# A change to a kernel

A Trainium2 kernel in raw Bass. Each change is traced through the code before it is run; then its result is given, and at the end why.

## The inputs

The reference program's inputs, by name, type and shape:

~~~text
L0_attn_x: float32 [16, 256, 128]
L0_attn_w_attn: float32 [128, 384]
L0_attn_b_attn: float32 [384]
L0_attn_w_proj: float32 [128, 128]
L0_attn_b_proj: float32 [128]
L0_ffn_router_w: float32 [128, 8]
L0_ffn_router_b: float32 [8]
L0_ffn_w1: float32 [8, 128, 1024]
L0_ffn_b1: float32 [8, 1024]
L0_ffn_w2: float32 [8, 512, 128]
L0_ffn_b2: float32 [8, 128]
L1_attn_Wq: float32 [128, 128]
L1_attn_Wk: float32 [128, 128]
L1_attn_Wv: float32 [128, 128]
L1_attn_Wo: float32 [128, 128]
L1_attn_gn_weight: float32 [128]
L1_attn_gn_bias: float32 [128]
L1_ffn_wqkv: float32 [2, 128, 1536]
L1_ffn_q_scale: float32 [2, 64]
L1_ffn_k_scale: float32 [2, 64]
L1_ffn_wo: float32 [2, 512, 128]
L1_ffn_ln_g: float32 [2, 128]
L1_ffn_ln_b: float32 [2, 128]
L1_ffn_w1: float32 [2, 128, 682]
L1_ffn_b1: float32 [2, 682]
L1_ffn_w2: float32 [2, 341, 128]
L1_ffn_b2: float32 [2, 128]
~~~

## The kernel

This version passes the check below. Parts that the changes do not touch are left out, as marked.

~~~python
import numpy as np
from contextlib import ExitStack
from dataclasses import dataclass
from typing import Callable
import concourse.bass as bass
from concourse import mybir
F32 = mybir.dt.float32
BF16 = mybir.dt.bfloat16
ACT = mybir.ActivationFunctionType
ALU = mybir.AluOpType
AX = mybir.AxisListType
P = 128
B, T = 16, 256
N = B * T
MASKED = -1e30
LH, LD, WIN = 8, 64, 64
CH = LH // 2
BAND = 256
EPS = 1e-5
# ... lines 20 to 26 left out
def rounds(eng, first, count, tail, body):
    for i in range(first):
        body(i)
    with eng.Fori(first, count) as i:
        body(i)
    for i in range(count, count + tail):
        body(i)
# ... lines 34 to 66 left out
def runs(u, total):
    return not isinstance(u, int) or 0 <= u < total
def is_first(u):
    return isinstance(u, int) and u == 0
def at_least(u, n):
    return not isinstance(u, int) or u >= n
def local_attention(nc, g, sem, room, layer, prev, turn=0, load_table=True):
    U = B * CH
    S0, B0, H0 = turn * U, turn * B, turn * 16 * B
    wq, wo, tab = g.l1_wqkv[layer], g.l1_wo[layer], g.l1_tab[layer]
    qk_ps, ss_ps, v_ps, ol, z_ps = g.bank[0], g.bank[1], g.bank[2][:, 0:T], g.bank[2][:, T:2 * T], g.bank[7][:, 0:T]
    s_ps, pt_ps = (g.bank[3], g.bank[4]), (g.bank[5], g.bank[6])
    sq, t1, t2, tS, t3, lnn, qk, v, hT = (room[x] for x in ("sq", "t1", "t2", "tS", "t3", "lnn", "qk", "v", "hT"))
    nm, ls, rl, pr, pt, oT = (room[x] for x in ("nm", "ls", "rl", "pr", "pt", "oT"))
    h_zero, proj_ready, sq_ready = sem("h_zero"), sem("proj_ready"), sem("sq_ready")
    h_there = [sem(f"h_there{k}") for k in range(2)]
    shuffled, ts_ready, summed, ss_ready, ln_ready = sem("shuffled"), sem("ts_ready"), sem("summed"), sem("ss_ready"), sem("ln_ready")
    rn_ready, qk_ready, s_ready, nm_ready, p_ready = sem("rn_ready"), sem("qk_ready"), sem("s_ready"), sem("nm_ready"), sem("p_ready")
    rl_ready, normed, pt_ready, pt_low, pt_high = sem("rl_ready"), sem("normed"), sem("pt_ready"), sem("pt_low"), sem("pt_high")
    vp_ready, v_ready, ol_ready, o_ready, wo_ready, z_ready = sem("vp_ready"), sem("v_ready"), sem("ol_ready"), sem("o_ready"), sem("wo_ready"), sem("z_ready")
    masked = sem("masked")
    mm = nc.tensor.matmul
    def tokens(x, b):
        return x[:, ds(b * T, T)] if not isinstance(b, int) else x[:, b * T:(b + 1) * T]
# ... lines 91 to 103 left out
    def tensor(pe):
        def body(i):
            for s, b, k, j in steps(i):
# ... lines 107 to 119 left out
                if runs(u, U):
                    c, of = (j - 1) % CH, k if j else 1 - k
# ... lines 122 to 188 left out
    def gpsimd(pool):
        def body(i):
# ... lines 191 to 209 left out
    def scalar(act):
        if load_table:
            act.preload_act_table_set(LN_EXP)
        def body(i):
            for s, b, k, j in steps(i):
                u = s - 3
                if runs(u, U):
# ... lines 217 to 219 left out
                    for h in range(2):
                        for t in range(2):
                            ins = act.activation(pr[:, (j - 3) % 2, h, t * P:(t + 1) * P], s_ps[h][:, t * P:(t + 1) * P], ACT.Exp,
                                                 bias=nm[:, (j - 3) % 2, h, t:t + 1], accum_out=ls[:, (j - 3) % 2, h, t:t + 1])
# ... lines 224 to 253 left out
    def vector(dve):
        band = g.band_q.unsqueeze(1).to_broadcast([P, 2, BAND])
        def body(i):
            for s, b, k, j in steps(i):
# ... lines 258 to 299 left out
                if runs(u, U):
# ... lines 301 to 303 left out
                    dve.tensor_copy(oT[:, j % 2, :], ol).then_inc(o_ready, 1)
# ... lines 305 to 307 left out
    def free(eng, bank):
        last = (shuffled, qk_ready, o_ready, p_ready, p_ready, pt_low, pt_high, z_ready)
        eng.wait_ge(last[bank], B0 + B if bank == 7 else S0 + U)
# ... lines 311 to 314 left out
def constants():
# ... lines 316 to 320 left out
    f["tiny"] = np.tile(np.array([1e-18, 10 * np.log(2.0), EPS, 0], np.float32), (P, 1))
# ... lines 322 to 324 left out
    half = np.arange(0, LD, 2, dtype=np.float32)
# ... lines 326 to 329 left out
    sc = base[None] ** power[:, None].astype(np.float64)
# ... lines 331 to 367 left out
def layer_norm(nc, g, sem, room, src, dst, center, mean, shift=False, gain=None, bias=None, load=None, prev=None, load_table=True, turn=0, shifted=0, gained=0, feed=None, banks=((0, 1, 2, 3), (4, 5)), early=None):
    W = 2 * T
    U = N // W
    NB, VB = len(banks[0]), len(banks[1])
    early = {} if early is None else early
# ... lines 373 to 375 left out
    sq, lnv, rstd = (room[x] for x in ("norm_sq", "norm_lnv", "norm_rstd"))
    h_zero, h_low, h_ready, c_ready, sq_ready = sem("h_zero"), sem("h_low"), sem("h_ready"), sem("c_ready"), sem("sq_ready")
    var_ready, ln_ready, r_ready, normed_ready, done = sem("var_ready"), sem("ln_ready"), sem("r_ready"), sem("normed_ready"), sem("done")
# ... lines 379 to 389 left out
    def gpsimd(pool):
        if shift:
            pool.memset(dst[64:P, :].rearrange("p (b t) -> p b t", t=T)[:, :, 0:1], 0.0).then_inc(h_zero, 1)
            for s in range(U):
# ... lines 394 to 398 left out
                if s == 0:
                    pool.wait_ge(h_zero, shifted + 1)
# ... lines 401 to 403 left out
    def tensor(pe):
        if feed is not None:
            feed.tensor(pe, 0)
        for s in range(U + 1):
            if feed is not None and s + 1 < U:
                feed.tensor(pe, s + 1)
            if s < U:
# ... lines 411 to 421 left out
                nc.tensor.matmul(cb[s % NB], center, part(dst if shift else src, s), start=True, stop=True).then_inc(c_ready, 1)
            u = s - 1
            if u >= 0:
                pe.wait_ge(sq_ready, S0 + u + 1)
                if u < VB and prev is not None:
                    prev.free(pe, banks[1][u])
                if u >= VB:
                    pe.wait_ge(ln_ready, S0 + u - VB + 1)
                nc.tensor.matmul(vb[u % VB], mean, sq[:, u % 4, :], start=True, stop=True).then_inc(var_ready, 1)
            meanwhile("tensor", pe, s)
    def scalar(act):
        if load_table:
            act.preload_act_table_set(LN_EXP)
        for s in range(U + LAG):
            u = s - LAG
            if u >= 0:
                act.wait_ge(var_ready, S0 + u + 1)
                if u >= 2:
                    act.wait_ge(r_ready, S0 + u - 1)
                act.activation(lnv[:, u % 2, :], vb[u % VB], ACT.Ln, bias=g.tiny[:, 2:3]).then_inc(ln_ready, 1)
            if s < U:
                act.wait_ge(c_ready, S0 + s + 1)
                if s >= 4:
                    act.wait_ge(var_ready, S0 + s - 3)
                act.activation(sq[:, s % 4, :], cb[s % NB], ACT.Square).then_inc(sq_ready, 1)
            if u >= 0:
                act.wait_ge(ln_ready, S0 + u + 1)
                if u >= 4:
                    act.wait_ge(normed_ready, S0 + u - 3)
                act.activation(rstd[:, u % 4, :], lnv[:, u % 2, :], ACT.Exp, scale=-0.5).then_inc(r_ready, 1)
            meanwhile("scalar", act, s)
    def vector(dve):
# ... lines 454 to 456 left out
        for u in range(U):
            if feed is not None and u + FED < U:
                feed.vector(dve, u + FED)
            dve.wait_ge(r_ready, S0 + u + 1)
            dve.tensor_tensor(part(dst, u), cb[u % NB], rstd[:, u % 4, :], ALU.mult).then_inc(normed_ready, 1)
            if gain is not None:
                dve.wait_ge(normed_ready, S0 + u + 1)
                dve.tensor_scalar(part(dst, u), part(dst, u), gain, bias, ALU.mult, ALU.add).then_inc(done, 1)
            meanwhile("vector", dve, u)
    def there(eng, s):
        eng.wait_ge(*((normed_ready, S0 + s + 1) if gain is None else (done, G0 + s + 1)))
    def free(eng, bank):
        if bank in banks[0]:
            last = max(u for u in range(U) if banks[0][u % NB] == bank)
            eng.wait_ge(normed_ready, S0 + last + 1)
        elif bank in banks[1]:
            last = max(u for u in range(U) if banks[1][u % VB] == bank)
            eng.wait_ge(ln_ready, S0 + last + 1)
# ... lines 475 to 479 left out
def gated_ffn(nc, g, sem, room, layer, last, prev, turn=0):
    W = 2 * T
# ... lines 482 to 486 left out
    up_ready, gl_ready, y_ready, down_ready, z_ready, x_ready = (sem(x) for x in ("up_ready", "gl_ready", "y_ready", "down_ready", "z_ready", "x_ready"))
# ... lines 488 to 491 left out
    def tensor(pe):
        def body(i):
            for j in range(2):
                s = 2 * i + j
                if runs(s, U):
                    prev.there(pe, s)
                    for c, (c0, n) in enumerate(HCH):
# ... lines 499 to 503 left out
                        for half in range(2):
                            ins = nc.tensor.matmul(g.bank[up_bank[c][half]][0:n], w1[:, half * HID + c0:half * HID + c0 + n], part(g.hn, s), start=True, stop=True)
                        ins.then_inc(up_ready, 1)
                u = s - 1
                if runs(u, U):
                    pe.wait_ge(y_ready, NC * S0 + NC * (u + 1))
                    if isinstance(u, int) and 0 <= u < 2:
# ... lines 511 to 516 left out
        rounds(pe, 2, U // 2, 1, body)
    def scalar(act):
        def body(i):
            for j in range(2):
                s = 2 * i + j
                if runs(s, U):
                    for c, (c0, n) in enumerate(HCH):
                        act.wait_ge(up_ready, NC * S0 + NC * s + c + 1)
                        act.activation(gl[0:n, c, :], g.bank[up_bank[c][1]][0:n], ACT.Gelu, bias=b1[0:n, NC + c:NC + c + 1]).then_inc(gl_ready, 1)
        rounds(act, 1, U // 2, 0, body)
    def vector(dve):
        def body(i):
            for j in range(2):
                s = 2 * i + j
                if runs(s, U):
                    for c, (c0, n) in enumerate(HCH):
# ... lines 533 to 535 left out
                        dve.scalar_tensor_tensor(y[0:n, j, c, :], g.bank[up_bank[c][0]][0:n], b1[0:n, c:c + 1], gl[0:n, c, :], ALU.add, ALU.mult).then_inc(y_ready, 1)
                u = s - 1
                if runs(u, U):
                    dve.wait_ge(down_ready, S0 + u + 1)
                    dve.scalar_tensor_tensor(part(g.z, u), g.bank[down_bank[1 - j]], b2, part(g.z, u), ALU.add, ALU.add).then_inc(z_ready, 1)
                    if last:
                        dve.wait_ge(z_ready, S0 + u + 1)
                        dve.scalar_tensor_tensor(part(g.x, u), part(g.z, u), 0.5, part(g.x, u), ALU.mult, ALU.add).then_inc(x_ready, 1)
        rounds(dve, 2, U // 2, 1, body)
    def there(eng, s):
        eng.wait_ge(*((x_ready, turn // 2 * U + s + 1) if last else (z_ready, S0 + s + 1)))
    def free(eng, bank):
        if bank in down_bank:
# ... lines 549 to 552 left out
def carve(space, shapes, at=0):
    room = {}
    for name, dims in shapes.items():
        n = int(np.prod(dims))
        axes = "abcd"[:len(dims)]
        room[name] = space[:, at:at + n].rearrange(f"p ({' '.join(axes)}) -> p {' '.join(axes)}", **dict(zip(axes, dims)))
        at += n
    return room, at
def store(nc, g, x_out, stored, prev):
    W = 2 * T
# ... lines 563 to 565 left out
            sp.dma_start(x_out[:, s * W:(s + 1) * W], g.x[:, s * W:(s + 1) * W]).then_inc(stored, 16)
        sp.wait_ge(stored, 16 * (N // W))
    return Stage(sync=sync, tensor=nothing, scalar=nothing, vector=nothing, gpsimd=nothing, there=prev.there, free=prev.free)
def layers(nc, g, begin, late, l0_tab, r1_tab, x_out, stored):
    W = 2 * T
    with ExitStack() as ctx:
        shared, held = {}, {}
        def of(kind):
            def named(x):
                if (kind, x) not in shared:
                    shared[kind, x] = ctx.enter_context(nc.semaphore(f"{kind}_{x}"))
                return shared[kind, x]
            return named
        def sb(name, shape, dt=F32):
            if name in scratch:
                return scratch[name]
            if name not in held:
                held[name] = ctx.enter_context(nc.sbuf_tensor(f"route_{name}", shape, dt))
# ... lines 584 to 590 stand in the diff
                     nm=[2, 2, 2], ls=[2, 2, 2], rl=[2, 2, 2])
        space = ctx.enter_context(nc.sbuf_tensor("space", [P, sum(int(np.prod(d)) for d in att.values())], F32))
        room, end = carve(space, att)
        re_room, re_end = carve(space, ret)
        assert re_end <= end - 2 * T - 2 * len(HCH) * W
        scratch, at = carve(space, moe)
        g.moe_room = scratch["room"]
        norm_room, at = carve(space, norm)
        ss_room, at = carve(space, small, at)
        assert at <= end
        ss_room.update(carve(space, dict(pr=[4, 2, TRI]))[0])
        behind, at = carve(g.big_rest, {**norm, "gl": [len(HCH), W]})
        room.update(behind)
        g.moe_ids = sb("ids", [P, BLOCKS], mybir.dt.uint32)
        def sparse(turn, begin, feed):
            out = [norm_and_route(nc, g, of("route"), sb, turn, begin, feed)]
            out.append(experts(nc, g, of("experts"), turn, out[-1]))
# ... lines 608 to 618 stand in the diff
        early = {}
        stages.append(layer_norm(nc, g, of("norm"), norm_room, g.x, g.hn, g.center, g.mean, prev=collected, feed=collected, turn=0,
                                 banks=((1, 2, 3), (4, 5)), early=early))
        stages.append(small_head_softmax(nc, g, of("ss"), ss_room, g.l0_w.rearrange("p (n c) -> p n c", n=3), l0_tab, g.l0_qkv_b, stages[-1],
                                         lambda pool: collected.there(pool, 0), early))
        moved, collected2 = sparse(2, None, project_residual(nc, g, of("project"), g.l0_wp, g.l0_bp, (5, 6), stages[-1], 0))
        stages += moved
        stages += half(collected2, 0, collected2)
# ... lines 627 to 637 stand in the diff
class Feed:
    sync: Callable
    tensor: Callable
    vector: Callable
    there: Callable
    free: Callable
def project_residual(nc, g, sem, w, bias, banks, prev, turn):
    W = 2 * T
    S0 = turn * (N // W)
    out_ready, x_ready = sem("out_ready"), sem("x_ready")
    def part(x, s):
        return x[:, s * W:(s + 1) * W]
    def tensor(pe, s):
        prev.there(pe, s)
        if s < 2:
            prev.free(pe, banks[s])
        else:
            pe.wait_ge(x_ready, S0 + s - 1)
        nc.tensor.matmul(g.bank[banks[s % 2]], w, part(g.hn, s), start=True, stop=True).then_inc(out_ready, 1)
    def vector(dve, s):
        dve.wait_ge(out_ready, S0 + s + 1)
        if bias is None:
            dve.tensor_tensor(part(g.x, s), g.bank[banks[s % 2]], part(g.x, s), ALU.add).then_inc(x_ready, 1)
        else:
            dve.scalar_tensor_tensor(part(g.x, s), g.bank[banks[s % 2]], bias, part(g.x, s), ALU.add, ALU.add).then_inc(x_ready, 1)
    def there(eng, s):
        eng.wait_ge(x_ready, S0 + s + 1)
    def free(eng, bank):
        if bank in banks:
            eng.wait_ge(x_ready, S0 + N // W - 1 + banks.index(bank))
        else:
            prev.free(eng, bank)
    return Feed(sync=nothing, tensor=tensor, vector=vector, there=there, free=free)
SH, SD = 16, 8
EACH = 8
TRI = 384
def small_head_softmax(nc, g, sem, room, w, tab, bias, prev, room_free, early):
    U = B * EACH
    SLOTS = 4
    head_ps, ol = g.bank[0], g.bank[1][:, 0:T]
# ... lines 678 to 680 left out
    hT, xb, turn, qk, qz, vm, nm, ls, rl, pr = (room[x] for x in ("hT", "xb", "turn", "qk", "qz", "vm", "nm", "ls", "rl", "pr"))
    pt = g.z[:, 0:SLOTS * 2 * TRI].rearrange("p (s h n) -> p s h n", s=SLOTS, h=2)
    t1, t2 = (g.z[:, 8 * TRI + n * 2 * T:8 * TRI + (n + 1) * 2 * T] for n in range(2))
    names = ("v_zero", "h_ready", "proj_ready", "xb_ready", "vp_ready", "v_ready", "swapped", "turned", "qk_ready", "qz_ready",
             "s_ready", "nm_ready", "p_ready", "rl_ready", "normed", "pt_ready", "pt_low", "pt_high", "pv_ready", "out_ready")
    (v_zero, h_ready, proj_ready, xb_ready, vp_ready, v_ready, swapped, turned, qk_ready, qz_ready,
     s_ready, nm_ready, p_ready, rl_ready, normed, pt_ready, pt_low, pt_high, pv_ready, out_ready) = (sem(x) for x in names)
    mm = nc.tensor.matmul
    def tokens(x, b):
        return x[:, ds(b * T, T)] if not isinstance(b, int) else x[:, b * T:(b + 1) * T]
# ... lines 691 to 697 left out
    def of(b, e, lag):
        return b if e >= lag else b - 1
    def tensor_project(pe, b):
        if at_least(b, 1):
            pe.wait_ge(v_ready, b)
        if is_first(b):
            prev.there(pe, 0)
            prev.free(pe, 0)
        if isinstance(b, int) and b == 1:
            prev.there(pe, B // 2 - 1)
        for n in range(2):
            ins = mm(head_ps[:, n * T:(n + 1) * T], w[:, n, :], tokens(g.hn, b), start=(n == 0), stop=(n == 1), skip_group_check=True)
        ins.then_inc(proj_ready, 1)
    def tensor_values(pe, b):
        pe.wait_ge(h_ready, b + 1)
        pe.wait_ge(xb_ready, b + 1)
        for t in range(2):
            ins = mm(head_ps[:, t * P:(t + 1) * P], hT[:, t * P:(t + 1) * P], w[:, 2, :], start=(t == 0), stop=(t == 1), skip_group_check=True)
        ins.then_inc(vp_ready, 1)
    def tensor(pe):
        def body(i):
            for s, b, k, e in steps(i):
                if runs(s, U):
                    jj, bank = e // 2, s_ps[e % 2]
                    if e % 2 == 0:
                        pe.wait_ge(qz_ready, 4 * b + jj + 1)
# ... lines 724 to 726 left out
                    if at_least(s, 2):
                        pe.wait_ge(p_ready, s - 1)
# ... lines 729 to 736 left out
                    ins.then_inc(s_ready, 1)
# ... lines 738 to 743 left out
                if runs(u, U):
                    kk, ee = place(k, e, 3)
                    pe.wait_ge(normed, u + 1)
# ... lines 747 to 757 left out
                if e % 2 and runs(u, U):
                    kk, ee = place(k, e, 5)
                    jj = ee // 2
                    pe.wait_ge(pt_low, u + 2)
                    pe.wait_ge(pt_high, u + 2)
                    if ee == 0:
# ... lines 764 to 766 left out
                        if at_least(b, 1):
                            pe.wait_ge(out_ready, b)
# ... lines 769 to 773 left out
                    ins.then_inc(pv_ready, 1)
        rounds(pe, 1, B // 2 - 1, 2, body)
    def gpsimd(pool):
        def carry(b):
# ... lines 778 to 783 left out
            pool.tensor_copy(hT[:, :], tokens(g.hn, b)).then_inc(h_ready, 1)
            pool.wait_ge(h_ready, b + 1)
        def total(b, k):
            pool.wait_ge(turned, b + 1)
            if at_least(b, 2):
                pool.wait_ge(s_ready, EACH * (b - 1))
            pool.tensor_tensor(qk[:, k, :], t1[:, :], t2[:, :], ALU.add).then_inc(qk_ready, 1)
            pool.wait_ge(qk_ready, b + 1)
        def body(i):
            for s, b, k, e in steps(i):
                u = s - 1
                if runs(u, U):
# ... lines 796 to 800 left out
                    ins.then_inc(normed, 1)
# ... lines 802 to 806 left out
        pool.memset(vm, 0.0).then_inc(v_zero, 1)
# ... lines 808 to 811 left out
    def scalar_biased(act, b):
        act.wait_ge(proj_ready, b + 1)
        if at_least(b, 1):
            act.wait_ge(turned, b)
# ... lines 816 to 819 left out
    def scalar_values(act, b, k):
        act.wait_ge(vp_ready, b + 1)
        if at_least(b, 2):
            act.wait_ge(pv_ready, 4 * (b - 1))
        for kt in range(2):
            dst = vm[:, k, kt, :].rearrange("p (j x) -> p j x", j=4)[:, :, 0:P].rearrange("p j (g y) -> p j g y", g=4)[:, :, :, 0:SD]
            src = head_ps[:, kt * P:(kt + 1) * P].rearrange("p (g j d) -> p j g d", g=4, j=4)
            ins = act.activation(dst, src, ACT.Copy)
        ins.then_inc(v_ready, 1)
    def scalar(act):
        def body(i):
            for s, b, k, e in steps(i):
                u = s - 1
                if runs(u, U):
# ... lines 834 to 837 left out
                    for t, (c0, c1) in enumerate(((0, P), (P, TRI))):
                        for h in range(2):
                            ins = act.activation(pr[:, ee % SLOTS, h, c0:c1], s_ps[ee % 2][h][:, c0:c1], ACT.Exp,
                                                 bias=nm[:, ee % 2, t, h:h + 1], accum_out=ls[:, ee % 2, t, h:h + 1])
                    ins.then_inc(p_ready, 1)
# ... lines 843 to 847 left out
                if e == 4 and runs(b - 1, B):
                    act.wait_ge(pv_ready, 4 * b)
                    act.activation(tokens(g.hn, b - 1), ol, ACT.Identity, bias=bias[:, 2:3]).then_inc(out_ready, 1)
                u = s - 3
                if runs(u, U):
                    kk, ee = place(k, e, 3)
                    act.wait_ge(pt_ready, u + 1)
                    if at_least(u, 4):
                        act.wait_ge(pv_ready, 4 * of(b, e, 3) + ee // 2 - 1)
                    act.activation(pt[:, ee % SLOTS, 1, :], pt_ps[1][:, 0:TRI], ACT.Copy).then_inc(pt_high, 1)
        rounds(act, 1, B // 2 - 1, 2, body)
    def vector_cosines(dve, b):
# ... lines 860 to 862 left out
        dve.tensor_tensor(t1, xb[:, :], tab[:, 0, :], ALU.mult)
    def vector_swap(dve, b):
        dve.stream_shuffle(turn[:, :], xb[:, :], [lane ^ 1 for lane in range(32)]).then_inc(swapped, 1)
    def vector_sines(dve, b):
        dve.wait_ge(swapped, b + 1)
        dve.tensor_tensor(t2, turn[:, :], tab[:, 1, :], ALU.mult).then_inc(turned, 1)
    def vector(dve):
        def queries(b, k, jj):
            dve.wait_ge(qk_ready, b + 1)
            if at_least(b, 2):
                dve.wait_ge(s_ready, EACH * (b - 1))
            dve.tensor_scalar(qz[:, k, jj, :], qk[:, k, 0:T], g.own8[:, jj:jj + 1], None, ALU.mult).then_inc(qz_ready, 1)
        def body(i):
            for s, b, k, e in steps(i):
                if runs(s, U):
                    dve.wait_ge(s_ready, s + 1)
                    if at_least(s, 2):
                        dve.wait_ge(p_ready, s - 1)
# ... lines 881 to 883 left out
                if runs(u, U):
                    kk, ee = place(k, e, 1)
                    dve.wait_ge(p_ready, u + 1)
                    if at_least(u, 2):
                        dve.wait_ge(normed, u - 1)
                    dve.reciprocal(rl[:, ee % 2, :, :], ls[:, ee % 2, :, :]).then_inc(rl_ready, 1)
                u = s - 3
                if runs(u, U):
                    kk, ee = place(k, e, 3)
                    dve.wait_ge(pt_ready, u + 1)
                    if at_least(u, 4):
                        dve.wait_ge(pv_ready, 4 * of(b, e, 3) + ee // 2 - 1)
# ... lines 896 to 902 left out
                        vector_swap(dve, b + 1)
                    if e == 3:
                        vector_sines(dve, b + 1)
                    if e >= 5:
                        queries(b + 1, 1 - k, e - 5)
        for jj in range(4):
            queries(0, 0, jj)
        rounds(dve, 1, B // 2 - 1, 2, body)
    early["tensor", 4] = [lambda pe: tensor_project(pe, 0)]
    early["tensor", 6] = [lambda pe: tensor_values(pe, 0)]
    early["scalar", 5] = [lambda act: scalar_biased(act, 0)]
    early["scalar", 8] = [lambda act: act.wait_ge(v_zero, 1), lambda act: scalar_values(act, 0, 0)]
    early["vector", 4] = [lambda dve: vector_cosines(dve, 0), lambda dve: vector_swap(dve, 0)]
    early["vector", 5] = [lambda dve: vector_sines(dve, 0)]
    def there(eng, s):
        eng.wait_ge(out_ready, 2 * s + 2)
    def free(eng, bank):
# ... lines 920 to 937 stand in the diff
    def steps(i):
        for k in range(2):
            for r in range(ROUNDS):
                yield 2 * (2 * i + k) + r, 2 * i + k, k, r
    def tensor_project(pe, b):
        if at_least(b, 1):
            pe.wait_ge(turned, b)
        if is_first(b):
            prev.there(pe, 0)
            prev.free(pe, 0)
        if isinstance(b, int) and b == 2:
            prev.there(pe, B // 2 - 1)
        for n in range(2):
            ins = mm(head_ps[:, n * T:(n + 1) * T], w[:, n, :], tokens(g.hn, b), start=(n == 0), stop=(n == 1), skip_group_check=True)
        ins.then_inc(proj_ready, 1)
    def tensor_values(pe, b):
        pe.wait_ge(h_ready, b + 1)
        if is_first(b):
            prev.free(pe, 1)
        if at_least(b, 1):
            pe.wait_ge(st_ready, b)
        for t in range(2):
            ins = mm(v_ps[:, t * P:(t + 1) * P], hT[:, t * P:(t + 1) * P], w[:, 2, :], start=(t == 0), stop=(t == 1), skip_group_check=True)
        ins.then_inc(vp_ready, 1)
    def tensor(pe):
        def keys_by_token(b, k):
            pe.wait_ge(qk_ready, b + 1)
            pe.wait_ge(v_ready, b + 1)
            nc.tensor.transpose(kt_ps, qk[:, k, T:T + P], g.ident32).then_inc(ktp_ready, 1)
        def state(b):
            pe.wait_ge(kt_ready, b + 1)
            mm(st_ps, kt[:, :], vn[:, :], start=True, stop=True).then_inc(stp_ready, 1)
        def body(i):
            for s, b, k, r in steps(i):
                if r == 0 and runs(b, B):
                    keys_by_token(b, k)
                if runs(b, B):
                    pe.wait_ge(kz_ready, 4 * b + 2 * r + 2)
                    if is_first(s):
                        for bank in range(3, 7):
                            prev.free(pe, bank)
                    if at_least(s, 1):
                        pe.wait_ge(p_ready, 2 * s)
                    for jl in range(2):
                        for t in range(2):
                            cs = slice(jl * T + t * P, jl * T + (t + 1) * P)
                            for q in range(4):
                                rs = slice(32 * q, 32 * q + 32)
                                ins = mm(s_ps[q][:, cs], kz[rs, k, 2 * r + jl, t * P:(t + 1) * P], qk[rs, k, t * P:(t + 1) * P],
                                         start=(jl == 0 and t == 0), stop=(jl == 1 and t == 1), skip_group_check=True)
# ... lines 988 to 993 stand in the diff
                    if rr == 0:
                        pe.wait_ge(v_ready, bb + 1)
                        if isinstance(bb, int) and bb < 2:
# ... lines 997 to 1002 stand in the diff
                            for q in range(4):
                                ins = mm(ol[kk][32 * q:32 * q + 32, t * P:(t + 1) * P], vm[:, kk, t, jj * P + 32 * q:jj * P + 32 * q + 32],
                                         pr[:, rr, jl, q, t * P:(t + 1) * P], start=(jj == 0 and t == 0), stop=False, skip_group_check=True)
                        ins.then_inc(pv_ready, 1)
                    if rr == 1:
                        pe.wait_ge(st_ready, bb + 1)
                        mm(ol[kk][:, P:T], st[:, kk, :], qk[:, kk, P:T], start=False, stop=True, skip_group_check=True).then_inc(ol_ready, 1)
                if r == 0 and runs(b, B):
# ... lines 1011 to 1017 stand in the diff
                pool.wait_ge(vp_ready, b)
            if is_first(b):
                prev.there(pool, 0)
            if isinstance(b, int) and b == 2:
                prev.there(pool, B // 2 - 1)
            pool.tensor_copy(hT[:, :], tokens(g.hn, b)).then_inc(h_ready, 1)
            pool.wait_ge(h_ready, b + 1)
        def rotate(b, k):
            pool.wait_ge(turned, b + 1)
            pool.tensor_tensor(t2[:, :], turn[:, :], tab[:, 1, :], ALU.mult).then_inc(t2_ready, 1)
            pool.wait_ge(t2_ready, b + 1)
            if at_least(b, 2):
                pool.wait_ge(ol_ready, b - 1)
            pool.tensor_tensor(qk[:, k, :], t1[:, :], t2[:, :], ALU.add).then_inc(qk_ready, 1)
            pool.wait_ge(qk_ready, b + 1)
        def body(i):
            for k in range(2):
# ... lines 1035 to 1038 left out
        room_free(pool)
        pool.memset(vm, 0.0).then_inc(v_zero, 1)
# ... lines 1041 to 1043 left out
        rounds(pool, 1, B // 2 - 1, 1, body)
    def scalar_values(act, b, k):
        act.wait_ge(vp_ready, b + 1)
        if at_least(b, 2):
            act.wait_ge(pv_ready, 4 * (b - 1))
        for t in range(2):
            dst = vm[:, k, t, :].rearrange("p (j x) -> p j x", j=4)[:, :, 0:P].rearrange("p j (g y) -> p j g y", g=4)[:, :, :, 0:SD]
            src = v_ps[:, t * P:(t + 1) * P].rearrange("p (g j d) -> p j g d", g=4, j=4)
            act.activation(dst, src, ACT.Copy)
        act.activation(vn[:, :], v_ps[:, 0:P], ACT.Copy).then_inc(v_ready, 1)
    def scalar(act):
        def keys(b, k, jj):
            act.wait_ge(qk_ready, b + 1)
            if at_least(b, 2):
                act.wait_ge(s_ready, ROUNDS * (b - 1))
            act.activation(kz[:, k, jj, :], qk[:, k, T:2 * T], ACT.Copy, scale=g.own8[:, jj:jj + 1]).then_inc(kz_ready, 1)
        def keys_by_token(b):
            act.wait_ge(ktp_ready, b + 1)
            if at_least(b, 1):
                act.wait_ge(stp_ready, b)
            act.activation(kt[:, :], kt_ps, ACT.Copy).then_inc(kt_ready, 1)
# ... lines 1065 to 1083 stand in the diff
            dve.wait_ge(qk_ready, b)
# ... lines 1085 to 1090 stand in the diff
                dve.wait_ge(ol_ready, b - 1)
            dve.scalar_tensor_tensor(st[:, k, :], st_ps, float(SD), g.head_mean, ALU.mult, ALU.mult).then_inc(st_ready, 1)
        def body(i):
            for s, b, k, r in steps(i):
                if runs(b, B):
                    dve.wait_ge(s_ready, s + 1)
# ... lines 1097 to 1118 stand in the diff
TILES = N // P
REGION = N + P
BLOCKS = TILES + EX - 1
def norm_and_route(nc, g, sem, sb, turn, begin=None, feed=None):
    W = 2 * T
    U = N // W
    PER = W // P
    NB = 3
    GROUPS = ((0, 1), (1, 2), (2, 4), (4, 6), (6, 8))
    ends_with = {u1 - 1: n for n, (u0, u1) in enumerate(GROUPS)}
    MOST = PER * max(u1 - u0 for u0, u1 in GROUPS)
    I32 = mybir.dt.int32
    S0, G0, ONE = (turn - 1) * U, (turn - 1) * len(GROUPS), turn - 1
    FED = (3, 6, 8)
    loads, spare_rows, arrived, rest_there = begin if begin is not None else (None, None, None, nothing)
    sq, lnv, rstd = sb("sq", [P, 4, W]), sb("lnv", [P, 2, W]), sb("rstd", [P, 4, W])
    logit, score = sb("logit", [P, MOST, EX]), sb("score", [P, MOST, EX])
# ... lines 1136 to 1147 left out
    names = ("c_ready", "sq_ready", "var_ready", "ln_ready", "r_ready", "normed_ready", "xt_ps", "xt_ready", "logits_ready", "logged",
             "onehot_ready", "taken_ready", "rank_ready", "rank_read", "place_ready", "stop_ps", "stop_ready", "id_ready", "step", "table_ready")
    (c_ready, sq_ready, var_ready, ln_ready, r_ready, normed_ready, xt_ps, xt_ready, logits_ready, logged,
     onehot_ready, taken_ready, rank_ready, rank_read, place_ready, stop_ps, stop_ready, id_ready, step, table_ready) = (sem(x) for x in names)
# ... lines 1152 to 1164 left out
    def tensor(pe):
        mm = nc.tensor.matmul
        for s in range(U + 5):
            if s < U:
# ... lines 1169 to 1178 left out
                mm(cb[s % NB], g.center, part(g.x, s), start=True, stop=True).then_inc(c_ready, 1)
            u = s - 1
            if 0 <= u < U:
                pe.wait_ge(sq_ready, S0 + u + 1)
                if u < 2 and feed is not None:
                    feed.free(pe, NB + u)
                if u >= 2:
                    pe.wait_ge(ln_ready, S0 + u - 1)
                mm(vb[u % 2], g.mean, sq[:, u % 4, :], start=True, stop=True).then_inc(var_ready, 1)
            u = s - 3
            if 0 <= u < U:
# ... lines 1190 to 1198 left out
                for k in range(PER):
                    t = PER * u + k
                    ins = nc.tensor.transpose(xt_bank[:, k * P:(k + 1) * P], g.hn[:, t * P:(t + 1) * P], g.ident32)
# ... lines 1202 to 1211 left out
            if n is not None:
                t0, t1 = (PER * u for u in GROUPS[n])
# ... lines 1214 to 1225 left out
        mm(rank_ps[:, 0, :], g.ones, taken[:, len(GROUPS), :], start=True, stop=True, skip_group_check=True).then_inc(stop_ps, 1)
    def scalar(act):
        if begin is not None:
            act.preload_act_table_set(LN_EXP)
        for s in range(U + 4):
# ... lines 1231 to 1235 left out
            if 0 <= u < U:
                act.wait_ge(var_ready, S0 + u + 1)
                if u >= 2:
                    act.wait_ge(r_ready, S0 + u - 1)
                act.activation(lnv[:, u % 2, :], vb[u % 2], ACT.Ln, bias=g.tiny[:, 2:3]).then_inc(ln_ready, 1)
            if s < U:
                act.wait_ge(c_ready, S0 + s + 1)
                if s >= 4:
                    act.wait_ge(var_ready, S0 + s - 3)
                act.activation(sq[:, s % 4, :], cb[s % NB], ACT.Square).then_inc(sq_ready, 1)
            if 0 <= u < U:
                act.wait_ge(ln_ready, S0 + u + 1)
                if u >= 4:
                    act.wait_ge(normed_ready, S0 + u - 3)
                act.activation(rstd[:, u % 4, :], lnv[:, u % 2, :], ACT.Exp, scale=-0.5).then_inc(r_ready, 1)
    def vector(dve):
# ... lines 1252 to 1256 left out
        def choose(n):
            u0, u1 = GROUPS[n]
            t0, t1 = PER * u0, PER * u1
# ... lines 1260 to 1262 left out
            lg, sc = logit[:, 0:k, :], score[:, 0:k, :]
            dve.wait_ge(logits_ready, S0 + u1)
            dve.tensor_tensor(lg, lg_ps[:, 0:k, :], each(g.router_b), ALU.add).then_inc(logged, 1)
# ... lines 1266 to 1270 left out
            dve.tensor_tensor(onehot[:, t0:t1, :], sc, one(top2[:, 0:k]), ALU.is_equal).then_inc(onehot_ready, 1)
            link(dve.tensor_tensor(count[:, 0:k, :], sc, one(top2[:, 0:k]), ALU.is_equal))
            link(dve.reduce_sum(added[:, :], count[:, 0:k, :].rearrange("p t e -> p e t"), AX.X))
            dve.tensor_tensor(taken[:, n + 1, :], taken[:, n, :], added[:, :], ALU.add).then_inc(taken_ready, 1)
            dve.wait_ge(taken_ready, G0 + n + 1)
        def place(n):
            t0, t1 = (PER * u for u in GROUPS[n])
# ... lines 1278 to 1280 left out
            dve.tensor_tensor(total[:, 0:k, :], rank_ps[:, 0:k, :], onehot[:, t0:t1, :], ALU.mult).then_inc(rank_read, 1)
            dve.wait_ge(rank_read, G0 + n + 1)
            link(dve.reduce_sum(pos[:, 0:k], total[:, 0:k, :], AX.X))
            dve.tensor_copy(g.place[:, t0:t1], pos[:, 0:k]).then_inc(place_ready, 1)
            dve.wait_ge(place_ready, G0 + n + 1)
        for s in range(U + 5):
# ... lines 1287 to 1290 left out
            if 0 <= u < U:
                dve.wait_ge(r_ready, S0 + u + 1)
                dve.tensor_tensor(part(g.hn, u), cb[u % NB], rstd[:, u % 4, :], ALU.mult).then_inc(normed_ready, 1)
# ... lines 1294 to 1343 left out
def experts(nc, g, sem, turn, prev):
# ... lines 1345 to 1349 left out
    room, at = {}, 0
    for name, n in sizes_of:
        room[name] = g.moe_room[:, at:at + n].rearrange("p (k c) -> p k c", k=DEEP if name in ("xb", "out") else 2)
# ... lines 1353 to 1355 left out
    xb_ready = [sem(f"xb_ready{k}") for k in range(DEEP)]
# ... lines 1357 to 1359 left out
    xT_ps, xT_ready, up_staged, down_staged, g_ready, a_ready, sg_ready, y_ready, down_ready, out_ready, id_ready = (sem(x) for x in names)
# ... lines 1361 to 1377 left out
    def gpsimd(pool):
# ... lines 1379 to 1381 left out
        for s in range(BLOCKS + 4):
# ... lines 1383 to 1389 left out
            if u >= 0:
                pool.wait_ge(id_ready, S0 + u + 1)
                pool.wait_ge(out_ready, S0 + u + 1)
                pool.indirect_dma_start(out=g.token_y, out_offset=bass.IndirectOffsetOnAxis(ap=ids[:, u:u + 1], axis=0),
                                        in_=out[:, u % DEEP, :], in_offset=None).then_inc(stored[u % DEEP], 16)
    def tensor(pe):
        mm = nc.tensor.matmul
# ... lines 1397 to 1471 left out
def collect(nc, g, sem, turn, prev):
# ... lines 1473 to 1476 left out
    turned, x_ready = sem("turned"), sem("x_ready")
# ... lines 1478 to 1496 left out
        if bank in banks:
# ... lines 1498 to 1514 left out
def program(nc, x_in, common_in, early_in, late_in, const_in, const16_in, x_out):
    f, b = constants()
    f, b = ({k: v.shape[1] for k, v in c.items()} for c in (f, b))
    with ExitStack() as ctx:
# ... lines 1519 to 1530 left out
        g.tiny = c32["tiny"]
        g.l1_base = c32["l1_base"]
        g.l0_tab = c32["l0_tab"]
        g.r1_tab = c32["r1_tab"]
        g.head_center = c32["head_center"]
        g.head_mean = c32["head_mean"]
        g.before, g.ones16 = c16["before"], c16["ones16"]
# ... lines 1538 to 1556 left out
        g.r1_w = w["r1_w"]
        g.r1_wo = w["r1_wo"]
        g.r1_gain = w["r1_gain"]
        g.r1_bias = w["r1_bias"]
# ... lines 1561 to 1569 left out
        psum = ctx.enter_context(nc.psum_tensor("psum", [P, 8, 512], F32))
        g.bank = [psum[:, k, :] for k in range(8)]
        g.bank_pair2, g.bank_pair3, g.bank_pair4 = (psum[:, k:k + 2, :] for k in range(2, 5))
        g.bank_quad3 = psum[:, 3:7, :]
        g.x, g.z, g.hn = sb("x", [P, N]), sb("z", [P, N]), sb("hn", [P, N])
# ... lines 1575 to 1577 left out
        l0_tab, r1_tab, base = (x.rearrange("p (a n) -> p a n", a=2) for x in (g.l0_tab, g.r1_tab, g.l1_base))
# ... lines 1579 to 1631 left out
def lay_out(x):
# ... lines 1633 to 1656 left out
    turned = np.arange(0, inner, LD)[:, None] + own[None, 0:LD]
    turned = turned.reshape(-1)
# ... lines 1659 to 1661 left out
        wl.append(np.stack([m.reshape(P, CH, P) for m in (q[:, turned], k[:, turned], v)], 1).reshape(P, -1))
# ... lines 1663 to 1677 left out
    for name, keys in (("common", COMMON), ("early", EARLY), ("late", LATE)):
# ... lines 1679 to 1693 left out
~~~

## The check

Each version is built for the chip and then run in the instruction-level simulator with its race detector on. The run must end, and the outputs must be finite and agree with the reference within bounds. A version can fail by a data race, a semaphore race, a deadlock, NaN or inf, wrong values, a read of memory that it has not written, or a refusal by the build. The simulator fills memory that was never written with NaN and refuses most reads of bytes that still belong to an earlier tile.

## Change 1, to the kernel above

~~~diff
--- before.py
+++ after.py
@@ -584,7 +584,7 @@
             return held[name]
         att = dict(sq=[2, 2 * T], t1=[2, 2 * T], t2=[2 * T], tS=[2 * T], t3=[2, 2 * T], lnn=[2 * T], qk=[2, 2 * T], v=[CH, 3, P],
                    nm=[2, 2, 2], ls=[2, 2, 2], rl=[2, 2, 2], pr=[2, 2, T], pt=[2, 2, T], oT=[2, T], hT=[2, T], y=[2, len(HCH), W])
-        ret = dict(hT=[T], turn=[2 * T], qk=[2, 2 * T], kz=[2, 4, T], vm=[2, 2, 4 * (P + SD)], vn=[P], kt=[P], st=[2, P], t1=[2 * T], t2=[2 * T])
+        ret = dict(hT=[T], turn=[2 * T], qk=[2, 2 * T], kz=[2, 4, T], vm=[2, 2, 4 * (P + SD)], vn=[P], kt=[P], st=[2, P], t1=[2 * T], t2=[2 * T], sq=[T], lnv=[T], rstd=[T])
         norm = dict(norm_sq=[4, W], norm_lnv=[2, W], norm_rstd=[4, W])
         moe = dict(sq=[4, W], lnv=[2, W], rstd=[4, W], room=[TILES * (P + 1)])
         small = dict(hT=[T], xb=[2 * T], turn=[2 * T], qk=[2, 2 * T], qz=[2, 4, T], vm=[2, 2, 4 * (P + SD)],
@@ -608,11 +608,11 @@
             return out, collect(nc, g, of("collect"), turn, out[-1])
         def half(prev, n, feed):
             out = [layer_norm(nc, g, of("norm"), room, g.x, g.z, g.center, g.mean, load=late if n == 0 else None, prev=prev, feed=feed,
-                              load_table=(n == 0), turn=5 * n + 1)]
+                              load_table=(n == 0), turn=4 * n + 1)]
             for l in range(2):
                 out.append(local_attention(nc, g, of("att"), room, l, out[-1], turn=2 * n + l, load_table=(l == 1)))
                 out.append(layer_norm(nc, g, of("norm"), room, g.z, g.hn, g.center, g.mean, shift=True, gain=g.l1_gain[:, l:l + 1], bias=g.l1_bias[:, l:l + 1],
-                                      prev=out[-1], load_table=False, turn=5 * n + 2 + l, shifted=2 * n + l, gained=3 * n + l))
+                                      prev=out[-1], load_table=False, turn=4 * n + 2 + l, shifted=2 * n + l, gained=2 * n + l))
                 out.append(gated_ffn(nc, g, of("gated"), room, l, l == 1, out[-1], turn=2 * n + l))
             return out
         stages, collected = sparse(1, begin, None)
@@ -627,11 +627,10 @@
         attended = stages[-3]
         early = {}
         stages.append(layer_norm(nc, g, of("norm"), room, g.x, g.hn, g.center, g.mean, prev=stages[-1], turn=4, banks=((2, 3, 6), (4, 5)), early=early))
-        stages.append(retention(nc, g, of("ret"), re_room, g.r1_w.rearrange("p (n c) -> p n c", n=3), r1_tab, stages[-1],
+        stages.append(retention(nc, g, of("ret"), re_room, g.r1_w.rearrange("p (n c) -> p n c", n=3), r1_tab,
+                                g.r1_wo, g.r1_gain, g.r1_bias, stages[-1],
                                 lambda pool: attended.there(pool, B // 2 - 1), early))
-        stages.append(layer_norm(nc, g, of("norm"), room, g.hn, g.hn, g.head_center, g.head_mean, gain=g.r1_gain, bias=g.r1_bias,
-                                 prev=stages[-1], load_table=False, turn=5, gained=2))
-        stages += half(stages[-1], 1, project_residual(nc, g, of("project"), g.r1_wo, None, (6, 7), stages[-1], 1))
+        stages += half(stages[-1], 1, None)
         stages.append(store(nc, g, x_out, stored, stages[-1]))
         in_one_block(nc, stages)
 @dataclass
@@ -920,18 +919,21 @@
         last = ((turned, B), (out_ready, B), (p_ready, U), (p_ready, U), (p_ready, U), (p_ready, U), (pt_low, U), (pt_high, U))
         eng.wait_ge(*last[bank])
     return Stage(sync=nothing, tensor=tensor, scalar=scalar, vector=vector, gpsimd=gpsimd, there=there, free=free)
-def retention(nc, g, sem, room, w, tab, prev, room_free, early):
+def retention(nc, g, sem, room, w, tab, wo, gain, bias, prev, room_free, early):
     ROUNDS = 2
     head_ps, side_ps = g.bank[0], g.bank[1]
     v_ps, kt_ps, st_ps = side_ps[:, 0:T], side_ps[:, T:T + P], side_ps[:, T + P:2 * T]
     s_ps = g.bank[3:7]
     ol = (g.bank[2], g.bank[7])
     hT, turn, qk, kz, vm, vn, kt, st, t1, t2 = (room[x] for x in ("hT", "turn", "qk", "kz", "vm", "vn", "kt", "st", "t1", "t2"))
+    sq, lnv, rstd = (room[x] for x in ("sq", "lnv", "rstd"))
     pr = g.z[:, :].rearrange("p (r j q n) -> p r j q n", r=ROUNDS, j=2, q=4)
     names = ("v_zero", "h_ready", "proj_ready", "vp_ready", "v_ready", "turned", "t2_ready", "qk_ready", "kz_ready", "ktp_ready", "kt_ready",
-             "stp_ready", "st_ready", "s_ready", "p_ready", "pv_ready", "ol_ready", "out_ready")
+             "stp_ready", "st_ready", "s_ready", "p_ready", "pv_ready", "ol_ready", "out_ready",
+             "c_ready", "sq_ready", "var_ready", "ln_ready", "r_ready", "normed", "scaled", "moved", "x_ready")
     (v_zero, h_ready, proj_ready, vp_ready, v_ready, turned, t2_ready, qk_ready, kz_ready, ktp_ready, kt_ready,
-     stp_ready, st_ready, s_ready, p_ready, pv_ready, ol_ready, out_ready) = (sem(x) for x in names)
+     stp_ready, st_ready, s_ready, p_ready, pv_ready, ol_ready, out_ready,
+     c_ready, sq_ready, var_ready, ln_ready, r_ready, normed, scaled, moved, x_ready) = (sem(x) for x in names)
     mm = nc.tensor.matmul
     def tokens(x, b):
         return x[:, ds(b * T, T)] if not isinstance(b, int) else x[:, b * T:(b + 1) * T]
@@ -988,6 +990,9 @@
                     ins.then_inc(s_ready, 1)
                 if r == 1 and runs(b + 1, B):
                     tensor_values(pe, b + 1)
+                if r == 1 and runs(b - 2, B):
+                    pe.wait_ge(scaled, b - 1)
+                    mm(ol[k][:, T:2 * T], wo, tokens(g.hn, b - 2), start=True, stop=True).then_inc(moved, 1)
                 bb, kk, rr = (b, k, 0) if r else (b - 1, 1 - k, 1)
                 if runs(bb, B):
                     pe.wait_ge(p_ready, 2 * s)
@@ -997,6 +1002,7 @@
                             prev.free(pe, (2, 7)[bb])
                         if at_least(bb, 2):
                             pe.wait_ge(out_ready, bb - 1)
+                            pe.wait_ge(ln_ready, bb - 1)
                     for jl in range(2):
                         jj = 2 * rr + jl
                         for t in range(2):
@@ -1011,7 +1017,16 @@
                     state(b)
                 if r == 0 and runs(b + 2, B):
                     tensor_project(pe, b + 2)
-        rounds(pe, 1, B // 2 - 1, 2, body)
+                if runs(b - 1, B):
+                    if r == 0:
+                        pe.wait_ge(out_ready, b)
+                        if at_least(b, 3):
+                            pe.wait_ge(x_ready, b - 2)
+                        mm(ol[1 - k][:, T:2 * T], g.head_center, tokens(g.hn, b - 1), start=True, stop=True).then_inc(c_ready, 1)
+                    else:
+                        pe.wait_ge(sq_ready, b)
+                        mm(ol[1 - k][:, 0:T], g.head_mean, sq, start=True, stop=True).then_inc(var_ready, 1)
+        rounds(pe, 2, B // 2 - 1, 3, body)
     def gpsimd(pool):
         def carry(b):
             if at_least(b, 1):
@@ -1065,19 +1080,39 @@
         def body(i):
             for s, b, k, r in steps(i):
                 if r == 0:
+                    if runs(b - 2, B):
+                        act.wait_ge(var_ready, b - 1)
+                        act.activation(lnv, ol[k][:, 0:T], ACT.Ln, bias=g.tiny[:, 2:3]).then_inc(ln_ready, 1)
                     if runs(b, B):
                         keys_by_token(b)
+                    if runs(b - 2, B):
+                        act.wait_ge(ln_ready, b - 1)
+                        if at_least(b, 3):
+                            act.wait_ge(normed, b - 2)
+                        act.activation(rstd, lnv, ACT.Exp, scale=-0.5).then_inc(r_ready, 1)
                     if runs(b - 1, B):
                         act.wait_ge(ol_ready, b)
                         act.activation(tokens(g.hn, b - 1), ol[1 - k][:, 0:T], ACT.Copy).then_inc(out_ready, 1)
                     if runs(b + 1, B):
-                        for jj in range(4):
+                        for jj in range(2):
                             keys(b + 1, 1 - k, jj)
-                if r == 1 and runs(b + 1, B):
-                    scalar_values(act, b + 1, 1 - k)
+                    if runs(b - 2, B):
+                        act.wait_ge(normed, b - 1)
+                        act.activation(tokens(g.hn, b - 2), tokens(g.hn, b - 2), ACT.Identity, bias=bias, scale=gain).then_inc(scaled, 1)
+                    if runs(b + 1, B):
+                        for jj in range(2, 4):
+                            keys(b + 1, 1 - k, jj)
+                if r == 1:
+                    if runs(b - 1, B):
+                        act.wait_ge(c_ready, b)
+                        if at_least(b, 2):
+                            act.wait_ge(var_ready, b - 1)
+                        act.activation(sq, ol[1 - k][:, T:2 * T], ACT.Square).then_inc(sq_ready, 1)
+                    if runs(b + 1, B):
+                        scalar_values(act, b + 1, 1 - k)
         for jj in range(4):
             keys(0, 0, jj)
-        rounds(act, 1, B // 2 - 1, 2, body)
+        rounds(act, 2, B // 2 - 1, 3, body)
     def vector_rotate(dve, b):
         dve.wait_ge(proj_ready, b + 1)
         if at_least(b, 1):
@@ -1085,6 +1120,12 @@
         dve.tensor_tensor(t1[:, :], head_ps, tab[:, 0, :], ALU.mult)
         dve.stream_shuffle(turn[:, :], head_ps, [lane ^ 4 for lane in range(32)]).then_inc(turned, 1)
     def vector(dve):
+        def normalise(b, k):
+            dve.wait_ge(r_ready, b + 1)
+            dve.tensor_tensor(tokens(g.hn, b), ol[k][:, T:2 * T], rstd, ALU.mult).then_inc(normed, 1)
+        def residual(b, k):
+            dve.wait_ge(moved, b + 1)
+            dve.tensor_tensor(tokens(g.x, b), ol[k][:, T:2 * T], tokens(g.x, b), ALU.add).then_inc(x_ready, 1)
         def state(b, k):
             dve.wait_ge(stp_ready, b + 1)
             if at_least(b, 2):
@@ -1097,22 +1138,28 @@
                     if at_least(s, 2):
                         dve.wait_ge(pv_ready, 2 * (s - 1))
                     for jl in range(2):
+                        if r == 0 and jl == 1 and runs(b - 2, B):
+                            normalise(b - 2, k)
                         dve.tensor_tensor(pr[:, r, jl, :, :], g.bank_quad3[:, :, jl * T:(jl + 1) * T], g.tri_01.unsqueeze(1).to_broadcast([P, 4, T]), ALU.mult).then_inc(p_ready, 1)
+                if r == 0 and runs(b - 2, B) and not runs(b, B):
+                    normalise(b - 2, k)
                 if r == 0 and runs(b, B):
                     state(b, k)
+                if r == 0 and runs(b - 3, B):
+                    residual(b - 3, 1 - k)
                 if r == 1 and runs(b + 2, B):
                     vector_rotate(dve, b + 2)
         vector_rotate(dve, 1)
-        rounds(dve, 1, B // 2 - 1, 2, body)
+        rounds(dve, 2, B // 2 - 1, 3, body)
     early["tensor", 4] = [lambda pe: tensor_project(pe, 0)]
     early["tensor", 6] = [lambda pe: tensor_values(pe, 0)]
     early["tensor", 8] = [lambda pe: tensor_project(pe, 1)]
     early["scalar", 8] = [lambda act: act.wait_ge(v_zero, 1), lambda act: scalar_values(act, 0, 0)]
     early["vector", 4] = [lambda dve: vector_rotate(dve, 0)]
     def there(eng, s):
-        eng.wait_ge(out_ready, 2 * s + 2)
+        eng.wait_ge(x_ready, 2 * s + 2)
     def free(eng, bank):
-        last = {0: (turned, B), 1: (st_ready, B), 2: (out_ready, B), 7: (out_ready, B)}
+        last = {0: (turned, B), 1: (st_ready, B), 2: (x_ready, B), 7: (x_ready, B)}
         eng.wait_ge(*last.get(bank, (p_ready, 4 * B)))
     return Stage(sync=nothing, tensor=tensor, scalar=scalar, vector=vector, gpsimd=gpsimd, there=there, free=free)
 EX, FH = 8, 512
~~~

### Trace

1. Hunks in order.
- `ret` gains `sq=[T], lnv=[T], rstd=[T]`, 768 floats at the end of `re_room`.
- `half` renumbers: `turn=4 * n + 1`, `4 * n + 2 + l`, `gained=2 * n + l`.
- The stage list drops one `layer_norm` and the second `project_residual`; `retention` receives `wo, gain, bias`.
- `retention` gains nine semaphores.
- PE gains the `moved`, `c_ready` and `var_ready` matmuls in `ol` (banks 2 and 7), and a `ln_ready` wait.
- ACT gains Ln, Exp, Identity and Square; DVE gains `normalise` and `residual`.
- Loops become `rounds(…, 2, B // 2 - 1, 3, body)`; `there` and `free` use `x_ready`.

2. Space. The assert needs `re_end <= end - 2 * T - 2 * len(HCH) * W`. Old `ret` is 256+512+1024+2048+2176+128+128+256+512+512 = 7552 floats; the new total is 8320. `att` without `y` is 10264, so the limit is 10264 - 512 = 9752. It holds. The new names cover floats 7552 to 8320, old `pr` and `pt` of attention, whose readers precede the intervening norm on PE.

3. Counters. Norm turns are 0; 1, 2, 3; 4; then 5, 6, 7, consecutive. `gained` runs 0, 1, 2, 3 now that the dropped norm (`gained=2`) is gone. `shifted` keeps 0 to 3. `project` is used once, at turn 0. These agree.

4. Loop range. Integers i = 0, 1; symbolic i = 2..6 gives b = 4..13; tail i = 7, 8, 9 gives b up to 19. Symbolic `runs` is always true: b-3 >= 1 and b+2 <= 15 are in range. `residual(15)` runs at b = 18, k = 0, bank `ol[1]`, the parity of 15. No trip is lost.

5. Data order of one batch. Copy of `ol` gives `out_ready`; centering waits `out_ready, b`; Square waits `c_ready, b`; the mean matmul waits `sq_ready, b`; Ln waits `var_ready, b - 1`; Exp waits `ln_ready`; `normalise` waits `r_ready`; Identity waits `normed, b - 1`; the `wo` matmul waits `scaled, b - 1`; `residual` waits `moved`. At b = 4, batch 2 needs `var_ready` 3, from PE step (3, 1). The values match.

6. Buffer reuse. `sq` is single and is rewritten after `var_ready, b - 1`. `rstd` is rewritten after `normed, b - 2`. `lnv`: Ln of b-2 follows the ACT wait on `normed` of b-3, which implies that Exp of b-3 ended. All covered.

7. Deadlock? PE at (b, 0) waits for `out_ready, b`, whose ACT copy waits for `ol_ready, b`, issued earlier on PE. It also waits `x_ready, b - 2`: `residual(b - 3)` sits behind DVE `state(b, k)`, whose `stp_ready` PE issues before that wait. `normalise` between the two `p_ready` increments needs Exp, fed by PE step (b-1, 1); PE at (b, 0) does not need this trip's `p_ready`. No cycle.

8. Accumulation bits. The `moved` matmul with `start=True` into `ol[k][:, T:2 * T]` precedes the opening of group b in `ol[k]`. The next start in that bank is centering, after the group's `stop=True` and its copy. The mean matmul goes to the other bank. No open group is cleared.

9. Operands. `wo`, `head_center`, `head_mean` and `sq` are SBUF; outputs are 256 columns within a bank. Each DVE instruction has a single PSUM input. The Identity takes [P, 1] `gain` and `bias`, the form `keys` uses for scale. Legal.

10. Bank sharing, PE against DVE. `residual(b)` reads `ol[..][:, T:2 * T]` while PE may accumulate batch b+2 in columns 0:T of the same bank. The Trainium skill's PSUM page says two engines in the same bank and quadrant collide even at disjoint columns. Is there an order? PE issues `moved` for b, then accumulates b+2, waiting only `p_ready`, `v_ready`, `out_ready` and `ln_ready` (for rr = 1, also `st_ready`), never `x_ready`.
In a middle trip (DVE step b = 6, `residual(3)`), DVE first runs `state(6, k)`, which waits `stp_ready` 7. PE issues that matmul after the rr = 1 products of batch 5, and matmuls complete in order. So `residual(3)` comes after them. It closes, but only through `state`.

11. The same at the tail, b = 16. `if r == 0 and runs(b, B): state(b, k)` is false. DVE does `normalise(14, 0)`, then `residual(13, 1)` reading bank 7. Its waits are `r_ready` 15 and `moved` 14; both are satisfied by PE work up to the mean matmul of batch 14 at the end of step (15, 1).
PE then enters (16, 0): no score matmuls, `bb = 15`, `kk = 1`, so it accumulates in bank 7. Its waits are `p_ready` 64 and, before the last matmul, `st_ready` 16; both are met by DVE steps up to b = 15. Nothing links the sixteen products and the `st` matmul to `residual(13)`.
The `x_ready, b - 2` = 14 wait guards only the centering matmul that comes after them. The read and the writes lie in one bank over all quadrants, unordered.

12. Overlap in time. After the mean matmul of 14, ACT needs Ln and Exp and DVE one multiply, roughly a microsecond or more, before `residual(13)` starts. PE has 17 fp32 matmuls in that window. Coincidence is plausible, though not proven.

13. ACT against DVE. In middle trips the ACT copy of b-1 reads `ol[1 - k][:, 0:T]` after `ol_ready`, while `residual(b - 3, 1 - k)` reads the other half of that bank after `stp_ready`. No semaphore orders the copy before the residual. The page counts reads against reads as collisions as well, so this is a second weak place, met from b = 3 onward.

14. Other ends. `free` for banks 2 and 7 waits `x_ready` B. The next norm writes `g.z` (holding `pr`) only after its own PE chain, behind the last retention product. Fine. Line 411 and its neighbours are left out; whether that `layer_norm` waits `prev.there` when `feed` is None is not shown.

15. Weighing. Data flow, counts, space and deadlock all close. What stays open is bank 2/7 sharing: first the copy against `residual`, and certainly unordered the PE products of batch 15 against `residual(13)` in bank 7. The forecast is a PSUM bank conflict reported as a race; the doubt is whether the detector counts disjoint columns.

Verdict before the run: it fails with a data race (chance of passing: 40 in 100).

### Result

The version failed with a data race.

~~~text
PsumBankConflict: PSUM bank conflict (core 0): DVE READ(psum) and the earlier Activation READ(psum) both use PSUM bank 2, partitions 0-31, and nothing orders them: the earlier instruction is Activation instruction #2792 and engine DVE is only synchronized with Activation instructions through #2791.
Prior Instruction I-12593 : ACT Activation wait:S[ret_ol_ready]>=3 out=[dt.float32@hn_set+512:[[4096, 128], [1, 256]]] in=[dt.float32@psum_set+1024:[[4096, 128], [1, 256]], 0, 1, 0] func=ActivationFunctionType.Copy  update:S[ret_out_ready]++1
Current Instruction I-18488 : DVE TensorTensor wait:S[ret_moved]>=1 out=[dt.float32@x_set:[[4096, 128], [1, 256]]] in=[dt.float32@psum_set+1280:[[4096, 128], [1, 256]], dt.float32@x_set:[[4096, 128], [1, 256]]] op=AluOpType.add  update:S[ret_x_ready]++1
~~~

## Trying a fix

Step 13 found it: Activation #2792, the `Copy` behind `ret_ol_ready` 3, reads bank 2 for batch 2, and `residual(0, 0)`, behind `ret_moved` 1, reads it unordered. `residual` needs `out_ready` `b + 3`; that wait also closes step 11's tail.

~~~diff
--- before.py
+++ after.py
@@ -1125,4 +1125,6 @@
             dve.tensor_tensor(tokens(g.hn, b), ol[k][:, T:2 * T], rstd, ALU.mult).then_inc(normed, 1)
         def residual(b, k):
+            if runs(b + 2, B):
+                dve.wait_ge(out_ready, b + 3)
             dve.wait_ge(moved, b + 1)
             dve.tensor_tensor(tokens(g.x, b), ol[k][:, T:2 * T], tokens(g.x, b), ALU.add).then_inc(x_ready, 1)
~~~

The copy of batch b + 2 follows all its products, so its `out_ready` puts `residual(b)` behind both ACT and PE, tail included. Batches 14 and 15 have no such copy, and `runs` skips their wait, so no count exceeds 16. The copy needs only earlier DVE steps, so no cycle appears. Centering still waits for `x_ready`. The remaining risk is a second fault in left-out lines. Chance of passing: 86 in 100.

The patched version passed the check.

The run confirms that `residual` behind `out_ready` passes the check in simulation; the patched version was not run on a chip. The patch cures the fault: the ACT copy of batch b + 2 ends before `residual(b)` reads that bank. The DVE instructions issued behind that wait come after the copy too. No run tested the tail of step 11 alone; by the code, `residual(13, 1)` now waits for `out_ready` 16, after the products of batch 15.

## Why change 1 failed

The rule is on the Trainium skill's PSUM page: two engines in one bank and quadrant must be ordered, reads and disjoint columns included. `stp_ready` proves the products done, not ACT's copy of them. On a chip, reads that overlap in time raise a collision error and mostly return wrong data. Before change 1, DVE read no `ol` in retention, so only PE and ACT met in these banks.

The trace in hindsight. Step 13 decided it, with the pair of reads and the trip, from b = 3. Step 15's doubt, whether disjoint columns count, is settled: they do. Step 11's unordered pair in the tail holds on a recount (16 products and one `st` matmul), but the earlier conflict was the one reported; the patched version orders that pair too. Step 12's overlap in time is an estimate. Step 14 leaves a wait in `layer_norm` open because of left-out lines.

To carry over. When a change gives an engine a new read or write in a PSUM bank, list every other engine's access to the same quadrants of that bank, at any columns and reads included, and find an order for each pair, by one wait or a chain of them; a wait that proves only the matmul done does not cover another engine's copy.
